# A change to a kernel

A Trainium2 kernel in Tile. Each change is traced through the code before it is run; then its result is given, and at the end why.

## The inputs

From the reference program:

~~~python
kernel_name = 'mk_adj_resnorm_d2_adj_256_068f74'
~~~

The reference program's inputs, by name, type and shape:

~~~text
x: float32 [2708, 256]
adj: float32 [2708, 2708]
L0_gnn_W1: float32 [64, 256]
L0_gnn_W2: float32 [64, 64]
L0_gnn_W3: float32 [64, 256]
L0_gnn_U1: float32 [2, 256, 256]
L0_gnn_U2: float32 [2, 256, 256]
L0_gnn_ln_g: float32 [256]
L0_gnn_ln_b: float32 [256]
L1_gnn_W: float32 [4, 256, 64]
L1_gnn_a: float32 [4, 128, 1]
~~~

## The kernel

This version passes the check below. Parts that the changes do not touch are left out, as marked.

~~~python
from contextlib import ExitStack
import concourse.bass as bass
import concourse.tile as tile
from concourse import mybir
from concourse.masks import make_identity
from concourse._compat import with_exitstack
F32 = mybir.dt.float32
BF16 = mybir.dt.bfloat16
I32 = mybir.dt.int32
AF = mybir.ActivationFunctionType
ALU = mybir.AluOpType
AX = mybir.AxisListType
PSUM = bass.MemoryType.PSUM
P = 128
TOP_P = 0.9
LN_EPS = 1e-5
NEG_SLOPE = 0.2
CHUNK = 512
CHUNKS_0, SORTED_0 = 16, 56
CHUNKS_1, SORTED_1 = 28, 48
SEGS = 7
GUESS = (-15.51493, 1.904322, -0.01908268)
STEP = (0.8376, 6.606, 0.9177, 3.68, 3.28)
JUMP = (0.665, 13.0, 0.2)
NARROW = 26.0
SPEND_BETWEEN, SPEND_1 = 7, (7, 6, 7, 7, 6, 7)
HELD, WAITING = 6, 4
LN2 = 0.6931471805599453
Z_LOW, Z_HIGH = 1e-25, 1e30
@with_exitstack
def kernel_body(
    ctx: ExitStack,
    tc: tile.TileContext,
    x: bass.AP,
    adj: bass.AP,
    adjT: bass.AP,
    w1T: bass.AP,
    w2T: bass.AP,
    w3T: bass.AP,
    u1T: bass.AP,
    u2T: bass.AP,
    ln_g: bass.AP,
    ln_b: bass.AP,
    gat_w: bass.AP,
    gat_a: bass.AP,
    out: bass.AP,
):
    nc = tc.nc
    N, D = x.shape
    DA = w1T.shape[1]
    STEPS = u1T.shape[0]
    H, _, FO = gat_w.shape
    DC = D // P
    NT = (N + P - 1) // P
    rows = [P] * 16 + [110] * 6
    assert sum(rows) == N and len(rows) == NT
    off = [sum(rows[:t]) for t in range(NT + 1)]
    chunks = [(c, min(CHUNK, N - c)) for c in range(0, N, CHUNK)]
    HT = NT // 2
    groups = []
    for t in range(NT):
        if groups and len(groups[-1]) < 4 and rows[groups[-1][0]] == rows[t]:
            groups[-1].append(t)
        else:
            groups.append([t])
    assert STEPS == 2 and DC == 2 and DA == 64 and H * FO == D
    const = ctx.enter_context(tc.tile_pool(name="const", bufs=1))
    small = ctx.enter_context(tc.tile_pool(name="small", bufs=4))
    def by_tile(dst, src, nt0=0, nt1=NT):
        t = nt0
        while t < nt1:
            u = t
            while u < nt1 and rows[u] == rows[t]:
                u += 1
            nc.sync.dma_start(
                dst[: rows[t], t - nt0 : u - nt0, :],
                src[off[t] : off[u]].rearrange("(t p) d -> p t d", p=rows[t]),
            )
            t = u
    xe = const.tile([P, NT, D + 1], F32, name="xe")
    nc.gpsimd.memset(xe[:, :, D : D + 1], 1.0)
    wx = const.tile([P, DC, D + 2 * H], F32, name="wx")
    ident = const.tile([P, P], F32, name="ident")
    make_identity(nc, ident)
    offdiag = const.tile([P, P], F32, name="offdiag")
    nc.vector.tensor_scalar(offdiag, ident, -1.0, 1.0, op0=ALU.mult, op1=ALU.add)
    minus_half = const.tile([P, 1], F32, name="minus_half")
    nc.gpsimd.memset(minus_half, -0.5)
    sb, tj, s_src = (const.tile([P, NT, H], F32, name=k) for k in ("sb", "tj", "s_src"))
    kept = ctx.enter_context(tc.tile_pool(name="kept", bufs=1, space=bass.MemoryType.DRAM))
    vd = [kept.tile([P, D], F32, name=f"v_{t}") for t in range(NT)]
    bad = const.tile([1, 1], I32, name="bad")
    g_sb = const.tile([P, D], F32, name="g_sb")
    b_sb = const.tile([P, D], F32, name="b_sb")
    nc.scalar.dma_start(g_sb, ln_g.partition_broadcast(P))
    nc.scalar.dma_start(b_sb, ln_b.partition_broadcast(P))
    LATE = 2
    x_late = const.tile([P, LATE, D], F32, name="x_late")
    engines = {nc.tensor.engine, nc.scalar.engine, nc.vector.engine, nc.gpsimd.engine}
    def load_x(dst):
        step = 4
        for t0 in range(0, NT, step):
            by_tile(dst[:, t0:, 0:D], x, t0, min(t0 + step, NT))
    def layernorm(dst, src, m):
        st = small.tile([P, 6], F32, name="ln_st")
        nc.vector.bn_stats(st[:m], src)
        mv = small.tile([P, 2], F32, name="ln_mv")
        nc.vector.bn_aggr(mv[:m], st[:m])
        ve = small.tile([P, 1], F32, name="ln_ve")
        nc.gpsimd.tensor_scalar(ve[:m], mv[:m, 1:2], LN_EPS, None, op0=ALU.add)
        rs = small.tile([P, 1], F32, name="ln_rs")
        nc.gpsimd.tensor_tensor(rs[:m], ve[:m], minus_half[:m], op=ALU.pow)
        nc.vector.tensor_scalar(
            dst, src, mv[:m, 0:1], rs[:m], op0=ALU.subtract, op1=ALU.mult
        )
    def sources(t, pool, room):
        m = rows[t]
        tp = room()
        for c in range(DC):
            nc.tensor.transpose(tp[:, c, :m], xe[:m, t, c * P : (c + 1) * P], ident[:m, :m])
        xT = pool.tile([P, DC, P], F32, name="xT")
        nc.scalar.copy(xT[:, :, :m], tp[:, 0:DC, :m])
        yield
        wp = room().rearrange("p a b -> p (a b)")
        for c in range(DC):
            nc.tensor.matmul(
                wp[:m, : D + 2 * H], xT[:, c, :m], wx[:, c, :],
                start=(c == 0), stop=(c == DC - 1),
            )
        nc.scalar.activation(sb[:m, t, :], wp[:m, D : D + H], AF.Exp)
        nc.scalar.activation(tj[:m, t, :], wp[:m, D : D + H], AF.Exp, scale=NEG_SLOPE - 1.0)
        nc.scalar.copy(s_src[:m, t, :], wp[:m, D + H : D + 2 * H])
        vt = pool.tile([P, D], F32, name="cs")
        for h in range(H):
            cols = slice(h * FO, (h + 1) * FO)
            nc.scalar.activation(
                vt[:m, cols], wp[:m, cols], AF.Copy, scale=sb[:m, t, h : h + 1]
            )
        nc.sync.dma_start(vd[t][:m], vt[:m])
    def norms(t, xt):
        m = rows[t]
        hh = xe[:m, t, 0:D]
        for last in range(2):
            st = small.tile([P, 6], F32, name="ln_st")[:m]
            mv = small.tile([P, 2], F32, name="ln_mv")[:m]
            nc.vector.bn_stats(st, hh)
            nc.vector.bn_aggr(mv, st)
            yield
            ve = small.tile([P, 1], F32, name="ln_ve")[:m]
            rs = small.tile([P, 1], F32, name="ln_rs")[:m]
            nc.gpsimd.tensor_scalar(ve, mv[:, 1:2], LN_EPS, None, op0=ALU.add)
            nc.gpsimd.tensor_tensor(rs, ve, minus_half[:m], op=ALU.pow)
            yield
            nc.vector.tensor_scalar(
                hh, hh, mv[:, 0:1], rs, op0=ALU.subtract, op1=ALU.mult
            )
            yield
            if not last:
                nc.gpsimd.tensor_mul(hh, hh, g_sb[:m])
                nc.gpsimd.tensor_add(hh, hh, b_sb[:m])
                nc.gpsimd.tensor_add(hh, hh, xt[:m])
                yield
    GT = 8
    spans = [list(range(g, min(g + GT, NT))) for g in range(0, NT, GT)]
    GW = GT * rows[0]
    assert all(rows[t] == rows[span[0]] for span in spans for t in span)
    shared = [
        kept.tile([len(span) * H, rows[span[0]]], F32, name=f"shared{g}")
        for g, span in enumerate(spans)
    ]
    line = const.tile([GT * H, P], F32, name="line")
    def share(g, tr):
        span, m = spans[g], rows[spans[g][0]]
        k = len(span) * H
        nc.tensor.transpose(
            tr[:k, 0, :m],
            s_src[:m, span[0] : span[-1] + 1, :].rearrange("p t h -> p (t h)"), ident[:m, :m],
        )
        nc.scalar.activation(line[:k, :m], tr[:k, 0, :m], AF.Exp, scale=1.0 - NEG_SLOPE)
        nc.sync.dma_start(shared[g], line[:k, :m])
    def spread(g, r):
        lines = shared[g].rearrange("(t h) m -> h t m", h=H)
        n = len(spans[g]) * rows[spans[g][0]]
        for k in range(2):
            for h in range(2):
                nc.sync.dma_start(
                    r[k][:, h, :n].rearrange("p (t m) -> p t m", t=len(spans[g])),
                    lines[2 * k + h].partition_broadcast(P),
                )
    def room(pool):
        return [
            pool.tile([P, N], F32, name="e")[:, : 2 * GW].rearrange("p (h i) -> p h i", h=2)
            for _ in range(2)
        ]
    def turned(e, m, n, pool, ps, copy):
        grp = groups[n]
        tr = ps.tile([P, 4, P], F32, name="tr")
        for q, t in enumerate(grp):
            nc.tensor.transpose(
                tr[: rows[t], q, :m], e[:m, off[t] : off[t + 1]], ident[:m, :m]
            )
        eT = pool.tile([P, 4, P], F32, name="eT")
        k = rows[grp[0]]
        copy(eT[:k, : len(grp), :m], tr[:k, : len(grp), :m])
        return eT
    def weigh(acc, ahead, m, value, turn_next, between=None):
        for n, grp in enumerate(groups):
            eT, ahead = ahead, turn_next(n + 1)
            for q, t in enumerate(grp):
                nc.tensor.matmul(
                    acc, eT[: rows[t], q, :m], value(t),
                    start=(t == 0), stop=(t == NT - 1),
                )
            if between:
                between(n)
        return ahead
    def general_layer0():
        with ExitStack() as l0:
            rowp = l0.enter_context(tc.tile_pool(name="rowp", bufs=2))
            w0 = l0.enter_context(tc.tile_pool(name="w0", bufs=1))
            w1_sb = w0.tile([P, DC, DA], F32, name="w1_sb")
            w3_sb = w0.tile([P, DC, DA], F32, name="w3_sb")
            w2_sb = w0.tile([P, DA], F32, name="w2_sb")
            u_sb = w0.tile([P, STEPS, 2, DC, D], F32, name="u_sb")
            load_x(xe)
            nc.scalar.dma_start(w1_sb, w1T.rearrange("(c p) e -> p c e", p=P))
            nc.scalar.dma_start(w3_sb, w3T.rearrange("(c p) e -> p c e", p=P))
            for s in range(STEPS):
                nc.scalar.dma_start(w2_sb[s * DA : (s + 1) * DA, :], w2T)
            for s in range(STEPS):
                for k, u in enumerate((u1T, u2T)):
                    nc.scalar.dma_start(u_sb[:, s, k], u[s].rearrange("(c p) e -> p c e", p=P))
            NB = 24
            halves = w0.tile([P, NB], F32, name="halves")
            for k in range(NB):
                nc.gpsimd.memset(halves[:, k : k + 1], 2.0 ** (-k))
            keep = l0.enter_context(tc.tile_pool(name="keep", bufs=1))
            ep = l0.enter_context(tc.tile_pool(name="ep", bufs=2))
            wk = l0.enter_context(tc.tile_pool(name="wk", bufs=1))
            tpp = l0.enter_context(tc.tile_pool(name="tpp", bufs=4))
            adjp = l0.enter_context(tc.tile_pool(name="adjp", bufs=2))
            ps_lg = l0.enter_context(tc.tile_pool(name="ps_lg", bufs=2, space=PSUM))
            ps_tr = l0.enter_context(tc.tile_pool(name="ps_tr", bufs=2, space=PSUM))
            ps_ac = l0.enter_context(tc.tile_pool(name="ps_ac", bufs=2, space=PSUM))
            ps_sm = l0.enter_context(tc.tile_pool(name="ps_sm", bufs=2, space=PSUM))
            qT = keep.tile([P, N], F32, name="qT")
            kT = keep.tile([P, N], F32, name="kT")
            xf1 = keep.tile([P, NT, D], F32, name="xf1")
            xa1 = keep.tile([P, NT, D], F32, name="xa1")
            rinv = keep.tile([P, NT], F32, name="rinv")
            def project(s, t, src):
                m = rows[t]
                lo, hi = s * DA, (s + 1) * DA
                tp = ps_sm.tile([P, DC, P], F32, name="sm")
                for c in range(DC):
                    nc.tensor.transpose(tp[:, c, :m], src[:m, c * P : (c + 1) * P], ident[:m, :m])
                xT = rowp.tile([P, DC, P], F32, name="xT")
                nc.scalar.copy(xT[:, :, :m], tp[:, :, :m])
                pj = ps_sm.tile([P, 3, P], F32, name="sm")
                for n, w in enumerate((w1_sb, w3_sb)):
                    for c in range(DC):
                        nc.tensor.matmul(
                            pj[lo:hi, n, :m], w[:, c, :], xT[:, c, :m],
                            start=(c == 0), stop=(c == DC - 1),
                        )
                h1 = rowp.tile([P, P], F32, name="h1")
                nc.scalar.copy(h1[lo:hi, :m], pj[lo:hi, 0, :m])
                nc.scalar.copy(kT[lo:hi, off[t] : off[t + 1]], pj[lo:hi, 1, :m])
                nc.tensor.matmul(
                    pj[lo:hi, 2, :m], w2_sb[lo:hi, :], h1[lo:hi, :m], start=True, stop=True
                )
                nc.scalar.copy(qT[lo:hi, off[t] : off[t + 1]], pj[lo:hi, 2, :m])
            def scores(s, t):
                m = rows[t]
                lo, hi = s * DA, (s + 1) * DA
                e = ep.tile([P, N], F32, name="e")
                for c0, w in chunks:
                    lg = ps_lg.tile([P, CHUNK], F32, name="lg")
# ... lines 279 to 283 left out
                nmx = small.tile([P, 1], F32, name="nmx")
                nc.vector.tensor_reduce(nmx[:m], e[:m], axis=AX.X, op=ALU.max, negate=True)
                z = small.tile([P, 1], F32, name="z")
                nc.scalar.activation(e[:m], e[:m], AF.Exp, bias=nmx[:m], accum_out=z[:m])
                tau = small.tile([P, 1], F32, name="tau")
                nc.vector.tensor_scalar(tau[:m], z[:m], TOP_P, None, op0=ALU.mult)
                return e, tau
            def top_p(t, e, tau):
                m = rows[t]
                cand = small.tile([P, 1], F32, name="cand")
                mass = small.tile([P, 1], F32, name="mass")
                hit = small.tile([P, 1], F32, name="hit")
                nc.vector.memset(cand, 2.0 ** (-15 + 8))
                def evaluate():
                    scr = wk.tile([P, N], F32, name="scr")
                    nc.vector.scalar_tensor_tensor(
                        scr[:m], e[:m], cand[:m], e[:m],
                        op0=ALU.is_ge, op1=ALU.mult, accum_out=mass[:m],
                    )
# ... lines 303 to 313 left out
                bits = small.tile([P, NB], F32, name="bits")
# ... lines 315 to 332 left out
                same = wk.tile([P, N], BF16, name="same")
                n_same = small.tile([P, 1], F32, name="n_same")
# ... lines 335 to 338 left out
                ntheta = small.tile([P, 1], F32, name="ntheta")
                nc.vector.tensor_scalar(ntheta[:m], theta[:m], -1.0, None, op0=ALU.mult)
                rth = small.tile([P, 1], F32, name="rth")
                nc.vector.reciprocal(rth[:m], theta[:m])
                above = small.tile([P, 1], F32, name="above")
# ... lines 344 to 346 left out
                need = small.tile([P, 1], F32, name="need")
# ... lines 348 to 350 left out
                count = wk.tile([P, N], F32, name="scr")
# ... lines 352 to 361 left out
                rden = small.tile([P, 1], F32, name="rden")
                nc.vector.reciprocal(rden[:m], mass[:m])
                return rden
            def attend(t, e, rden, cur, dst):
                m = rows[t]
                ac = ps_ac.tile([P, CHUNK], F32, name="ac")
                def turn_next(n):
                    return turned(e, m, n, tpp, ps_tr, nc.scalar.copy) if n < len(groups) else None
                weigh(ac[:m, :D], turn_next(0), m, lambda j: cur[: rows[j], j, 0:D], turn_next)
                nc.scalar.activation(dst, ac[:m, :D], AF.Copy, scale=rden[:m])
            def walk(s, t, dst):
                m = rows[t]
                blk = adjp.tile([P, NT, P], F32, name="blk")
                by_tile(blk[:, :, :m], adjT[:, off[t] : off[t + 1]])
                cur, w = (xe, D + 1) if s == 0 else (xf1, D)
                ac = ps_ac.tile([P, CHUNK], F32, name="ac")
# ... lines 378 to 383 left out
                if s == 0:
                    rsum = small.tile([P, 1], F32, name="rsum")
                    nc.vector.tensor_scalar(rsum[:m], ac[:m, D : D + 1], 1.0, None, op0=ALU.add)
                    nc.vector.reciprocal(r, rsum[:m])
                own = rowp.tile([P, D], F32, name="own")
                nc.vector.tensor_add(own[:m], ac[:m, :D], cur[:m, t, 0:D])
                nc.vector.tensor_scalar(dst, own[:m], r, None, op0=ALU.mult)
            def finish(t, xf2, xa2):
                m = rows[t]
                terms = (xf1[:m, t, :], xa1[:m, t, :], xf2[:m], xa2[:m])
                yT = rowp.tile([P, STEPS * 2 * DC, P], F32, name="yT")
                for n in range(STEPS):
                    tp = ps_sm.tile([P, 2 * DC, P], F32, name="sm")
# ... lines 397 to 403 left out
                zp = ps_ac.tile([P, CHUNK], F32, name="ac")
# ... lines 405 to 411 left out
                hh = rowp.tile([P, D], F32, name="hh")
# ... lines 413 to 420 left out
            for s in range(STEPS):
                cur = xe if s == 0 else xa1
                ahead = scores(s, 0)
                for t in range(NT):
# ... lines 425 to 430 left out
                    else:
                        xf = rowp.tile([P, D], F32, name="xf2")
                        xa = rowp.tile([P, D], F32, name="xa2")
# ... lines 434 to 440 left out
            for t in range(NT):
                for _ in sources(t, rowp, lambda: ps_tr.tile([P, 4, P], F32, name="tr")):
                    pass
    def fast_layer0(ep, adjp):
        l0 = ExitStack()
        heldp, finp, rowp, w0, keep, sortp, tpp, wk = (
            l0.enter_context(tc.tile_pool(name=name, bufs=bufs))
# ... lines 448 to 452 left out
        ps_lg, ps_wk, ps_at, ps_tr = (
            l0.enter_context(tc.tile_pool(name=name, bufs=bufs, space=PSUM))
            for name, bufs in (("ps_lg", 2), ("ps_wk", 1), ("ps_at", 1), ("ps_tr", 2))
        )
        HN = N // 2
# ... lines 458 to 461 left out
        u_sb = w0.tile([P, 2, DC, STEPS, D], F32, name="u_sb")
        wkqk = w0.tile([P, DC, 3, DA], F32, name="wkqk")
        tmp = heldp.tile([P, D], F32, name="xa1")
        w1_raw = tmp[:, 0:P].rearrange("p (c e) -> p c e", c=DC)
        w2_sb = tmp[:DA, P : P + DA]
        w1_sb = heldp.tile([P, D], F32, name="xa1")[:DA].rearrange("p (c d) -> p c d", c=DC)
# ... lines 468 to 471 left out
        xm = keep.tile([P, NT, D], F32, name="xm")
# ... lines 473 to 476 left out
        def constant(name, value, width=1, pool=w0):
            c = pool.tile([P, width], F32, name=name)
            nc.gpsimd.memset(c, value)
            return c
# ... lines 481 to 485 left out
        place = w0.tile([P, 8], F32, name="place")
# ... lines 487 to 495 left out
        wants = const.tile([P, NT, SEGS], F32, name="wants")
        haves = const.tile([P, NT, SEGS], F32, name="haves")
        nc.gpsimd.memset(wants, 0.0)
        nc.gpsimd.memset(haves, 0.0)
        ba = keep.tile([P, NT, D], F32, name="ba")
        rinv = keep.tile([P, NT], F32, name="rinv")
        qT = keep.tile([P, N], F32, name="qT")
        dram = l0.enter_context(tc.tile_pool(name="dram", bufs=1, space=bass.MemoryType.DRAM))
        c1 = [dram.tile([P, D], F32, name=f"c1_{t}") for t in range(NT)]
        c2 = [dram.tile([P, D], F32, name=f"c2_{t}") for t in range(NT)]
        c3 = {t: dram.tile([P, D], F32, name=f"c3_{t}") for t in range(NT - WAITING)}
        kT = [wk.tile([P, HN], F32, name="junk"), keep.tile([P, HN], F32, name="kT1")]
        tr = ps_tr.tile([P, 4, P], F32, name="tr")
# ... lines 509 to 511 left out
        for c in range(DC):
            tr = ps_tr.tile([P, 4, P], F32, name="tr")
# ... lines 514 to 531 left out
        def turn(src, m, tp, copy, xT=None):
            if xT is None:
                xT = rowp.tile([P, DC, P], F32, name="xT")
            for c in range(DC):
                nc.tensor.transpose(
                    tp[:, c, :m], src[:m, c * P : (c + 1) * P], ident[:m, :m]
                )
            copy(xT[:, :, :m], tp[:, 0:DC, :m])
            return xT
        def scores(s, t):
            m = rows[t]
            cols = slice(off[t], off[t + 1])
            e = ep.tile([P, N], F32, name="e")
            halves = e.rearrange("p (h n) -> p h n", h=2)
            zp = small.tile([P, 3], F32, name="zp")
            for n, (c0, w) in enumerate(pieces):
                lg = ps_lg.tile([P, 2, CHUNK], F32, name="lg")
                for h in range(2):
                    part = slice(h * DA, (h + 1) * DA)
                    nc.tensor.matmul(
                        lg[:m, h, :w], qT[part, cols], kT[s][part, c0 : c0 + w],
                        start=True, stop=True,
                    )
# ... lines 555 to 566 left out
        def new(name, m):
            return small.tile([P, 1], F32, name=name)[:m]
        def tally(t, e, rth, func, name):
            m = rows[t]
            acc = new(name, m)
            junk = wk.tile([P, HN], F32, name="junk").bitcast(BF16)
            nc.scalar.activation(
                junk[:m], e[:m], func, scale=rth, bias=minus1[:m], accum_out=acc
            )
            return acc
# ... lines 577 to 608 left out
        def bound(t, e, z, tau, rth, sign, over):
# ... lines 610 to 626 left out
            scr = wk.tile([P, N], F32, name="scr")
# ... lines 628 to 633 left out
        def candidates(s, t, src):
            m = rows[t]
            size = -(-N // parts[s])
            cand = sortp.tile([P, CHUNKS_1, 8], F32, name="cand")[:m, : parts[s]]
            for n in range(parts[s]):
                if n == parts[s] // 2:
                    yield
                nc.vector.max(cand[:, n, :], src[:m, n * size : min(N, (n + 1) * size)])
            return cand
        def settle(s, t, e, cand, tau):
# ... lines 644 to 648 left out
            work = sortp.tile([P, CHUNKS_1 * 8], F32, name="work")[:m, : parts[s] * 8]
            top = sortp.tile([P, SORTED_0], F32, name="top")[:m, :want]
# ... lines 651 to 654 left out
            sums = sortp.tile([P, SORTED_0], F32, name="sums")[:m, :want]
# ... lines 656 to 666 left out
            if s:
                yield
                need = new("need", m)
                upto = small.tile([P, SEGS], F32, name="upto")[:m]
# ... lines 671 to 684 left out
                few = sortp.tile([P, SEGS, 8], F32, name="few")[:m]
                none = sortp.tile([P, SEGS, 8], F32, name="none")[:m]
# ... lines 687 to 695 left out
                key = wk.tile([P, N], F32, name="scr")
# ... lines 697 to 706 left out
        def search(s, t):
            e, z, tau = yield from scores(s, t)
            if s:
                seen = yield from survey(t, e, z, tau)
                src, rest = bound(t, e, z, tau, *seen)
            else:
                src, rest = e, tau
            yield
            cand = yield from candidates(s, t, src)
            yield
            ready[t] = e, (yield from settle(s, t, e, cand, rest))
        def walks():
# ... lines 719 to 722 left out
            def load(s, t, j0, j1):
                m = rows[t]
                blk = adjp.tile([P, NT - HT, P], F32, name="blk")
                by_tile(blk[:, :, :m], adjT[:, off[t] : off[t + 1]], j0, j1)
                return blk
            ahead = load(*queue[0])
            for n, (s, t, j0, j1) in enumerate(queue):
# ... lines 730 to 736 left out
                if j0 == 0:
                    ac = ps_wk.tile([P, CHUNK], F32, name="walk")
                    if s and t >= NT - LATE:
                        ca = x_late[:, t - NT + LATE, :]
                    else:
                        ca = finp.tile([P, D], F32, name="ca", bufs=4)
                    if s:
                        cb = finp.tile([P, D], F32, name="cb")
                        nc.sync.dma_start(ca[:m], x[off[t] : off[t + 1], :])
                        nc.sync.dma_start(cb[:m], c2[t][:m])
                        if t in c3:
                            assert t in stored
                            held[t] = finp.tile([P, D], F32, name="cc")
# ... lines 750 to 761 left out
        def after_walk0(t, ac, ca):
            m = rows[t]
            unfinished.add(t)
            r = rinv[:m, t : t + 1]
            xf = rowp.tile([P, D + 1], F32, name="xf")
            nc.vector.tensor_add(xf[:m], ac[:m, : D + 1], xe[:m, t, :])
            nc.vector.reciprocal(r, xf[:m, D : D + 1])
            yield
            nc.gpsimd.tensor_scalar(xf[:m, :D], xf[:m, :D], r, None, op0=ALU.mult)
            nc.gpsimd.tensor_add(xm[:m, t, :], xf[:m, :D], ca[:m])
            unfinished.remove(t)
        pair = []
        def after_attention0(t, xa):
            m = rows[t]
            yield
            if t % 2 == 0:
                pair[:] = [rowp.tile([P, DC, 2 * P], F32, name="xT2", bufs=1)]
            both = pair[0]
            xT = both[:, :, m * (t % 2) : m * (t % 2 + 1)]
            tp = ps_tr.tile([P, 4, P], F32, name="tr")
            turn(xa, m, tp, nc.scalar.copy, xT)
            yield
            if t % 2:
                pj = ps_tr.tile([P, 4, P], F32, name="tr").rearrange("p a b -> p (a b)")
# ... lines 786 to 788 left out
        def terms1(t, xT):
            m = rows[t]
            cy = ps_tr.tile([P, 4, P], F32, name="tr").rearrange("p a b -> p (a b)")
            for c in range(DC):
                nc.tensor.matmul(
                    cy[:m], xT[:, c, :], u_sb[:, 0, c].rearrange("p s e -> p (s e)"),
                    start=(c == 0), stop=(c == DC - 1),
                )
            cs = rowp.tile([P, D], F32, name="cs")
            nc.scalar.copy(cs[:m], cy[:m, 0:D])
            nc.scalar.copy(xe[:m, t, 0:D], cy[:m, D : 2 * D])
            nc.gpsimd.dma_start(c1[t][:m], cs[:m])
        def terms2(t, xT):
            m = rows[t]
            cy = ps_tr.tile([P, 4, P], F32, name="tr").rearrange("p a b -> p (a b)")
            for c in range(DC):
                nc.tensor.matmul(
                    cy[:m], xT[:, c, :m], u_sb[:, 1, c].rearrange("p s e -> p (s e)"),
                    start=(c == 0), stop=(c == DC - 1),
                )
            cs = rowp.tile([P, D], F32, name="cs")
            nc.scalar.copy(cs[:m], cy[:m, 0:D])
            nc.scalar.copy(ba[:m, t, :], cy[:m, D : 2 * D])
            nc.gpsimd.dma_start(c2[t][:m], cs[:m])
        def finish(t, ac, ca, cb):
            m = rows[t]
            xt = xe[:m, t, 0:D]
            xw = rowp.tile([P, D], F32, name="xw")[:m]
            nc.vector.tensor_add(xw, ac[:m, :D], xm[:m, t, :])
            yield
            nc.scalar.activation(xw, xw, AF.Copy, scale=rinv[:m, t : t + 1])
            while t not in held:
                yield
            nc.gpsimd.tensor_add(xt, ca[:m], cb[:m])
            nc.gpsimd.tensor_add(xt, xt, xw)
            nc.gpsimd.tensor_add(xt, xt, held.pop(t)[:m])
            if t < NT - LATE:
                yield
                yield from norms(t, ca)
                yield from sources(t, rowp, lambda: ps_tr.tile([P, 4, P], F32, name="tr"))
        going, doing, unfinished, stored = [], [], set(), set()
        ready, held = {}, {}
        stream = walks()
        owed = [0]
        def advance(parts):
            for g in list(parts):
                if next(g, parts) is parts:
                    parts.remove(g)
        def slot(spend, begin=None):
            advance(going)
            if begin and begin[1] < NT:
                going.append(search(*begin))
                next(going[-1])
            advance(doing)
            owed[0] += spend
            while owed[0] > 0:
                owed[0] -= 1
                if next(stream, True):
                    break
        ahead = []
        def step(s, cur, spend):
            first = None
            for t in range(NT):
                m = rows[t]
                e, rden = ready[t]
                ac = ps_at.tile([P, CHUNK], F32, name="att")
                if s and t == NT - 2:
                    share(0, ps_tr.tile([P, 4, P], F32, name="tr"))
                if s and t == NT - 1:
                    ahead.extend(room(ep))
                    spread(0, ahead)
                def between(n):
                    last = n == len(groups) - 1
                    if last:
                        xa = heldp.tile([P, D], F32, name="xa1")
                        nc.scalar.activation(xa[:m], ac[:m, :D], AF.Copy, scale=rden)
                        if s and t in c3:
                            nc.gpsimd.dma_start(c3[t][:m], xa[:m])
                            stored.add(t)
                        elif s:
                            held[t] = xa
                        else:
                            doing.append(after_attention0(t, xa))
                    slot(spend[n], (s, t + 3) if n == len(groups) - 2 else None)
                def turn_next(n):
                    u = t + n // len(groups)
                    if u == NT:
                        return None
                    return turned(ready[u][0], rows[u], n % len(groups), tpp, ps_tr, nc.scalar.copy)
                first = weigh(
                    ac[:m, :D], first or turn_next(0), m,
                    lambda j: cur[: rows[j], j, 0:D], turn_next, between,
                )
                ready.pop(t)
        def layer1_weights():
            tmp = wk.tile([P, N], F32, name="scr")
            wg = tmp[:, 0 : DC * D].rearrange("p (c h o) -> p c h o", c=DC, h=H)
            ga = tmp[:, DC * D : DC * D + 2 * D].rearrange("p (h o) -> p h o", h=H)
            pr = tmp[:, DC * D + 2 * D : DC * D + 3 * D].rearrange("p (h o) -> p h o", h=H)
            for c in range(DC):
                nc.sync.dma_start(
                    wg[:, c], gat_w[:, c * P : (c + 1) * P, :].rearrange("h p o -> p h o")
                )
            nc.sync.dma_start(
                ga.rearrange("p h o -> p (h o)"),
                gat_a.rearrange("h o u -> (h o u)").partition_broadcast(P),
            )
            for c in range(DC):
                nc.gpsimd.tensor_copy(wx[:, c, 0:D], wg[:, c].rearrange("p h o -> p (h o)"))
                for k in range(2):
                    lo = FO * (1 - k)
                    nc.vector.tensor_mul(pr, wg[:, c], ga[:, :, lo : lo + FO])
                    nc.vector.tensor_reduce(
                        wx[:, c, D + k * H : D + (k + 1) * H], pr, axis=AX.X, op=ALU.add
                    )
        x_turned = ba.rearrange("p t d -> p (t d)")[:, : DC * N].rearrange(
            "p (c n) -> p c n", c=DC
        )
        for grp in groups:
            k = rows[grp[0]]
            w, c0 = k * len(grp), off[grp[0]]
            tp = ps_lg.tile([P, 2, CHUNK], F32, name="lg")
            for c in range(DC):
                for q, t in enumerate(grp):
                    nc.tensor.transpose(
                        tp[:, c, q * k : (q + 1) * k], xm[:k, t, c * P : (c + 1) * P],
                        ident[:k, :k],
                    )
            xT = x_turned[:, :, c0 : c0 + w]
            nc.scalar.copy(xT[:, 0, :], tp[:, 0, :w])
            nc.vector.tensor_copy(xT[:, 1, :], tp[:, 1, :w])
            pj = ps_lg.tile([P, 2, CHUNK], F32, name="lg")[:, 0]
            project(0, c0, w, pj, xT, nc.scalar.copy, nc.vector.tensor_copy)
        with tc.manual_schedule(engines=engines):
            for n in range(10):
                slot(0, (0, n // 4) if n in (0, 4, 9) else None)
                for t in range(n * NT // 10, (n + 1) * NT // 10):
                    terms1(t, x_turned[:, :, off[t] : off[t + 1]])
            layer1_weights()
            step(0, xm, [0] * len(groups))
            while doing:
                slot(SPEND_BETWEEN)
            for t in range(3):
                for n in range(6):
                    slot(SPEND_BETWEEN, None if n else (1, t))
                    if (t, n) == (2, 2):
                        break
            step(1, ba, SPEND_1)
            owed[0] = 0
            while doing:
                slot(NT)
        def verdict(pt):
            good = small.tile([P, 2, NT], F32, name="good")
            for s, r in enumerate(sorted_):
                z, nxt, most, above, left = facts[s]
                ok, more = good[:, s, :], small.tile([P, NT], F32, name="more")
                nc.vector.tensor_tensor(ok, most, nxt, op=ALU.is_le)
                nc.vector.scalar_tensor_tensor(
                    ok, nxt, 0.0, ok, op0=ALU.is_gt, op1=ALU.mult
                )
                if s:
                    nc.vector.tensor_tensor(wants, wants, haves, op=ALU.min)
                    nc.vector.tensor_reduce(more, wants, axis=AX.X, op=ALU.max)
                    nc.vector.scalar_tensor_tensor(
                        ok, more, 8.0, ok, op0=ALU.is_le, op1=ALU.mult
                    )
                    nc.vector.tensor_tensor(more, most, nxt, op=ALU.is_equal)
                    nc.vector.tensor_add(above, above, left)
                    nc.vector.tensor_scalar(above, above, float(r), None, op0=ALU.is_lt)
                    nc.vector.tensor_mul(more, more, above)
                    nc.vector.scalar_tensor_tensor(
                        ok, more, 0.0, ok, op0=ALU.is_equal, op1=ALU.mult
                    )
                    nc.vector.scalar_tensor_tensor(
                        ok, left, float(r), ok, op0=ALU.is_lt, op1=ALU.mult
                    )
                else:
                    nc.vector.tensor_add(more, above, left)
                    nc.vector.scalar_tensor_tensor(
                        ok, more, float(r), ok, op0=ALU.is_equal, op1=ALU.mult
                    )
                nc.vector.scalar_tensor_tensor(
                    ok, z, Z_LOW, ok, op0=ALU.is_gt, op1=ALU.mult
                )
                nc.vector.scalar_tensor_tensor(
                    ok, z, Z_HIGH, ok, op0=ALU.is_lt, op1=ALU.mult
                )
            total = small.tile([P, 1], F32, name="total")
            nc.vector.tensor_reduce(
                total, good.rearrange("p s t -> p (s t)"), axis=AX.X, op=ALU.add
            )
            nc.tensor.matmul(pt, total, ones, start=True, stop=True)
            nc.vector.tensor_scalar(
                bad, pt, -1.0, float(2 * NT * P), op0=ALU.mult, op1=ALU.add
            )
        l0.close()
        return ahead, verdict
    def layer1(ep, adjp, r=None, verdict=None):
        l1 = ExitStack()
        pp, rp, pj, keep = (
            l1.enter_context(tc.tile_pool(name=name, bufs=bufs))
            for name, bufs in (("pp", 2), ("rp", 1), ("pj", 2), ("keep1", 1))
        )
        ps_u = l1.enter_context(tc.tile_pool(name="ps_u", bufs=2, space=PSUM))
        ps_v = l1.enter_context(tc.tile_pool(name="ps_v", bufs=1, space=PSUM))
        first = list(range(GT, NT - 2)) + list(range(GT)) + [NT - 2, NT - 1]
        v = {}
        for t in reversed(first):
            v[t] = keep.tile([P, H, FO], F32, name=f"v{t}")
        def aux():
            return ps_u.tile([P, H, P], F32, name="aux")
        def neighbours(g, j):
            k = rows[j]
            i0, i1 = off[spans[g][0]], off[spans[g][-1] + 1]
            bar = adjp.tile([P, NT - HT, P], F32, name="blk")
            bar = bar.rearrange("p t d -> p (t d)")[:k, : i1 - i0]
            nc.sync.dma_start(bar, adjT[off[j] : off[j + 1], i0:i1])
            nc.scalar.activation(bar, bar, AF.Sign)
            if j in spans[g]:
                own = bar[:, off[j] - i0 : off[j + 1] - i0]
                nc.gpsimd.tensor_mul(own, own, offdiag[:k, :k])
                nc.gpsimd.tensor_add(own, own, ident[:k, :k])
            nc.scalar.activation(bar, bar, AF.Square)
            return bar
        def settle(g, t, val, den, u, last):
            m = rows[t]
            cols = slice(off[t] - off[spans[g][0]], off[t + 1] - off[spans[g][0]])
            for q in range(2):
                nc.tensor.transpose(u[:m, q, :], val[:, q, cols], ident)
            nc.tensor.transpose(u[:m, 2, :], den[:, cols], ident)
            rden = small.tile([P, H], F32, name="rden")
            nc.vector.reciprocal(
                rden[:m], u[:m, 2, :].rearrange("p (h o) -> p h o", h=H)[:, :, 0]
            )
            res = pp.tile([P, H, FO], F32, name="res", bufs=3)
            sums = u[:m, 0:2, :].rearrange("p q (h o) -> p (q h) o", h=2)
            if last:
                nc.vector.tensor_tensor(
                    res[:m], sums, rden[:m].unsqueeze(2).to_broadcast([m, H, FO]), op=ALU.mult
                )
            else:
                for h in range(H):
                    nc.scalar.activation(
                        res[:m, h, :], sums[:, h, :], AF.Copy, scale=rden[:m, h : h + 1]
                    )
            yield
            flat = res[:m].rearrange("p h o -> p (h o)")
            nc.gpsimd.tensor_add(flat, flat, xe[:m, t, 0:D])
            yield
            st = small.tile([P, 6], F32, name="ln_st")[:m]
            mv = small.tile([P, 2], F32, name="ln_mv")[:m]
            nc.vector.bn_stats(st, flat)
            nc.vector.bn_aggr(mv, st)
            ve = small.tile([P, 1], F32, name="ln_ve")[:m]
            rs = small.tile([P, 1], F32, name="ln_rs")[:m]
            nc.gpsimd.tensor_scalar(ve, mv[:, 1:2], LN_EPS, None, op0=ALU.add)
            nc.gpsimd.tensor_tensor(rs, ve, minus_half[:m], op=ALU.pow)
            yield
            o = pp.tile([P, D], F32, name="o")[:m]
            nc.vector.tensor_scalar(
                o, flat, mv[:, 0:1], rs, op0=ALU.subtract, op1=ALU.mult
            )
            nc.sync.dma_start(out[off[t] : off[t + 1], :], o)
        if r is None:
            share(0, aux())
            r = room(ep)
            spread(0, r)
        order = [
            (g, n, j) for g in range(len(spans))
            for n, j in enumerate(range(NT) if g else first)
        ]
        cuts = []
        for span in spans:
            gw = off[span[-1] + 1] - off[span[0]]
            cuts.append([(c, min(CHUNK, gw - c)) for c in range(0, gw, CHUNK)])
        targets, masks, probs, acc = {0: r}, {}, {}, {}
        def mask(n):
            if n < len(order):
                g, _, j = order[n]
                if g == 0:
                    nc.sync.dma_start(
                        v[j][: rows[j]].rearrange("p h o -> p (h o)"), vd[j][: rows[j]]
                    )
                masks[n] = neighbours(g, j)
        def weights(n):
            if n < len(order):
                g, _, j = order[n]
                k, gw = rows[j], off[spans[g][-1] + 1] - off[spans[g][0]]
                probs[n] = [pj.tile([P, GW], F32, name=f"pt{h}") for h in range(H)]
                bar = masks.pop(n)
                for h, pt in enumerate(probs[n]):
                    nc.vector.scalar_tensor_tensor(
                        pt[:k, :gw], targets[g][h // 2][:k, h % 2, :gw], tj[:k, j, h : h + 1],
                        bar, op0=ALU.max, op1=ALU.mult,
                    )
        def values(n, heads):
            g, at, j = order[n]
            k, at = rows[j], dict(start=(at == 0), stop=(at == NT - 1), skip_group_check=True)
            for c, (c0, w) in enumerate(cuts[g]):
                for h in heads:
                    q = h % 2
                    nc.tensor.matmul(
                        acc[h // 2][c][q * FO : (q + 1) * FO, :w],
                        v[j][:k, h, :], probs[n][h][:k, c0 : c0 + w], **at,
                    )
        def denominators(n):
            g, at, j = order[n]
            k, at = rows[j], dict(start=(at == 0), stop=(at == NT - 1), skip_group_check=True)
            for c, (c0, w) in enumerate(cuts[g]):
                for h in range(H):
                    nc.tensor.matmul(
                        acc[2][c][h * 32 : (h + 1) * 32, :w],
                        sb[:k, j, h : h + 1].to_broadcast([k, 32]),
                        probs[n][h][:k, c0 : c0 + w], **at,
                    )
            del probs[n]
        def prepared(t):
            yield from norms(t, x_late[:, t - NT + LATE, :])
            yield from sources(t, pp, aux)
        late = [prepared(t) for t in range(NT - LATE, NT)] if verdict else []
        rest, running = [], []
        mask(0)
        mask(1)
        weights(0)
        for n, (g, i, j) in enumerate(order):
            span = spans[g]
            mask(n + 2)
            for part in list(late):
                if next(part, late) is late:
                    late.remove(part)
            for part in list(running):
                if next(part, running) is running:
                    running.remove(part)
            if rest and i >= 2 and i % 2 == 0:
                running.append(settle(*rest.pop(0)[:4], aux(), False))
                next(running[-1])
            if i == NT // 2 and g + 1 < len(spans):
                share(g + 1, aux())
                if g % 2:
                    targets[g + 1] = room(ep)
                else:
                    targets[g + 1] = [rp.tile([P, 2, GW], F32, name=f"r{q}") for q in range(2)]
                spread(g + 1, targets[g + 1])
            if i == 0:
                acc = [
                    [ps_v.tile([P, CHUNK], F32, name=f"acc{k}_{c}") for c in range(len(cuts[g]))]
                    for k in range(3)
                ]
            weights(n + 1)
            last = i == NT - 1
            if last:
                val = pp.tile([P, 2, GW], F32, name="val")
                den = pp.tile([P, GW], F32, name="den")
            for k in range(2):
                values(n, (2 * k, 2 * k + 1))
                if last:
                    for c, (c0, w) in enumerate(cuts[g]):
                        copy = nc.scalar.copy if c == 0 else nc.vector.tensor_copy
                        copy(val[:, k, c0 : c0 + w], acc[k][c][:, :w])
            denominators(n)
            if last:
                for c, (c0, w) in enumerate(cuts[g]):
                    copy = nc.scalar.copy if c == 0 else nc.vector.tensor_copy
                    copy(den[:, c0 : c0 + w], acc[2][c][:, :w])
                assert not rest and not late
                rest = [(g, t, val, den) for t in span]
            if verdict and (g, i) == (1, 3 * NT // 4 + 1):
                verdict(aux()[0:1, 0, 0:1])
        homes = [ps_v.tile([P, CHUNK], F32, name=f"acc{k}_{c}") for k in range(2) for c in range(2)]
        while rest or running:
            for part in list(running):
                if next(part, running) is running:
                    running.remove(part)
            if rest:
                u = homes.pop(0).rearrange("p (h m) -> p h m", h=H) if homes else aux()
                running.append(settle(*rest.pop(0), u, True))
                next(running[-1])
        l1.close()
    with ExitStack() as both:
        adjp = both.enter_context(tc.tile_pool(name="adjp", bufs=3))
        ep = both.enter_context(tc.tile_pool(name="ep", bufs=3))
        left = fast_layer0(ep, adjp)
        with tc.manual_schedule(engines=engines):
            layer1(ep, adjp, *left)
    flag = nc.values_load(bad[0:1, 0:1])
    with tc.If(flag > 0):
        general_layer0()
        with ExitStack() as again:
            adjp = again.enter_context(tc.tile_pool(name="adjp", bufs=3))
            ep = again.enter_context(tc.tile_pool(name="ep", bufs=3))
            layer1(ep, adjp)
_ARGS = [
    ("x", "x", None),
    ("adj", "adj", None),
    ("adjT", "adj", (1, 0)),
    ("w1T", "L0_gnn_W1", (1, 0)),
    ("w2T", "L0_gnn_W2", (1, 0)),
    ("w3T", "L0_gnn_W3", (1, 0)),
    ("u1T", "L0_gnn_U1", (0, 2, 1)),
    ("u2T", "L0_gnn_U2", (0, 2, 1)),
    ("ln_g", "L0_gnn_ln_g", None),
    ("ln_b", "L0_gnn_ln_b", None),
    ("gat_w", "L1_gnn_W", None),
    ("gat_a", "L1_gnn_a", None),
]
_OUT = ((2708, 256), "float32")
def kernel(**inputs):
    import numpy as _np
    import concourse.bacc as _bacc
    import concourse.tile as _tile
    from concourse import mybir as _mybir
    from concourse.bass_utils import run_bass_kernel_spmd as _run
    nc = _bacc.Bacc("TRN2", target_bir_lowering=False, num_devices=1)
    arrays, args = {}, []
    for name, source, order in _ARGS:
        a = _np.asarray(inputs[source])
        a = _np.ascontiguousarray(a if order is None else a.transpose(order))
        arrays[f"in_{name}_dram"] = a
        args.append(
            nc.dram_tensor(
                f"in_{name}_dram", a.shape, _mybir.dt.from_np(a.dtype), kind="ExternalInput"
            ).ap()
        )
    shape, dtype = _OUT
    dt = _mybir.dt.from_np(_np.dtype(dtype))
    args.append(nc.dram_tensor("out_0_dram", shape, dt, kind="ExternalOutput").ap())
    with _tile.TileContext(nc) as tc:
        kernel_body(tc, *args)
    r = _run(nc, [arrays], core_ids=[0])
    return r.results[0]["out_0_dram"]
~~~

## The check

Each version is built for the chip and then run in the instruction-level simulator with its race detector on. The run must end, and the outputs must be finite and agree with the reference within bounds. A version can fail by a data race, a semaphore race, a deadlock, NaN or inf, wrong values, a read of memory that it has not written, or a refusal by the build. The simulator fills memory that was never written with NaN and refuses most reads of bytes that still belong to an earlier tile. Tile gives a tile its slot at its first write; tiles of one tag take their slots in the order in which the code first writes them, while other ready work may be reordered; a deadlock over slots is found when the kernel is built.

## Change 1, to the kernel above

~~~diff
--- before.py
+++ after.py
@@ -94,7 +94,7 @@
     b_sb = const.tile([P, D], F32, name="b_sb")
     nc.scalar.dma_start(g_sb, ln_g.partition_broadcast(P))
     nc.scalar.dma_start(b_sb, ln_b.partition_broadcast(P))
-    LATE = 2
+    LATE = 4
     x_late = const.tile([P, LATE, D], F32, name="x_late")
     engines = {nc.tensor.engine, nc.scalar.engine, nc.vector.engine, nc.gpsimd.engine}
     def load_x(dst):
@@ -991,7 +991,7 @@
         )
         ps_u = l1.enter_context(tc.tile_pool(name="ps_u", bufs=2, space=PSUM))
         ps_v = l1.enter_context(tc.tile_pool(name="ps_v", bufs=1, space=PSUM))
-        first = list(range(GT, NT - 2)) + list(range(GT)) + [NT - 2, NT - 1]
+        first = list(range(GT, NT - LATE)) + list(range(GT)) + list(range(NT - LATE, NT))
         v = {}
         for t in reversed(first):
             v[t] = keep.tile([P, H, FO], F32, name=f"v{t}")
@@ -1113,7 +1113,7 @@
         for n, (g, i, j) in enumerate(order):
             span = spans[g]
             mask(n + 2)
-            for part in list(late):
+            for part in late[: n + 1]:
                 if next(part, late) is late:
                     late.remove(part)
             for part in list(running):
~~~

### Trace

1. Hunks in order.
 - Hunk 1: `LATE` goes from 2 to 4. `x_late` becomes [128, 4, 256] F32. The tests `t >= NT - LATE` (walks) and `t < NT - LATE` (finish), the `late` list and the index `t - NT + LATE` all move with it.
 - Hunk 2: `first`, the source order of span 0, and with it the creation order of the `v{t}` tiles.
 - Hunk 3: generators in `late` start one per trip. This touches tags `ln_*` (small, 4 slots), `xT` and `cs` (pp, 2 slots) and `aux` (ps_u, 2 banks).

2. Ranges. NT = 22, so NT - LATE = 18. `first` = 8..17 (10), 0..7 (8), 18..21 (4): 22 entries, each tile once. Every j has a `v[j]`, and `start` at position 0 and `stop` at 21 hold. `x_late` indices are 0..3 for t = 18..21, inside the new shape. Shapes close.

3. Who writes `x_late[:, 0..1]` for the two new tiles? In walks, `ca = x_late[:, t - NT + LATE, :]` is followed by `nc.sync.dma_start(ca[:m], x[off[t] : off[t + 1], :])`, m = 110. `norms` reads `xt[:m]` with the same m. Written before read, under the same tile. Part of walks is left out; the printed load suffices for this.

4. Does finish still complete tiles 18 and 19? It adds `ca`, `cb`, `xw` and `held.pop(t)` into `xe[:m, t, 0:D]`, then skips norms and sources. `c3` covers t < 22 - WAITING = 18, so these tiles use `held[t] = xa` as before. `while doing: slot(NT)` drains them before layer1, so `prepared(18)` finds its input in `xe`. Closed.

5. Generator timing. `norms` yields four times in its first pass and three in its second; `sources` yields once. That is 8 yields, 9 calls. Generator k starts at n = k and ends at n = k + 8: n = 8, 9, 10, 11. `late[: n + 1]` copies the list, so removal is safe. At n = 8 the first is removed; later slices cover all that remain. `assert not rest and not late` at n = 21 holds.

6. Are `vd`, `tj`, `sb` for 18..21 produced before use? `mask(n + 2)` reaches position 18 at n = 16, after the store to `vd[18]` at n = 8. Position 21 is masked at n = 19, after its store at n = 11. `weights(n + 1)` reads `tj` for tile 18 at n = 17. The DMA read-after-write through DRAM needs a completion wait, as the Trainium skill's DMA page says; `vd` comes from a tile pool, where Tile inserts that wait. Closed.

7. Could four generators exhaust two `xT` slots under the manual order? At n = 7 generator 0 fills its xT. At n = 8 it is called first, reads xT in its matmuls and ends; only then does generator 1 fill the second. At n = 9 generator 1 reads before generator 2 takes slot 0. Each waited release is earlier in program order. Started together, four fills would have preceded any read; the staggered slice prevents that.

8. `ln_mv` and `ln_rs`: fills run g0, g1, g2, g3 at n = 0..3, then g0 again at n = 4, reusing a slot last read at n = 2. Generator 1's second fill at n = 5 follows its read at n = 3. Four slots suffice.

9. PSUM: each `aux` tile is written and read inside one call. At n = 8 `wp` of generator 0 and `tp` of generator 1 follow each other with their ACT reads already issued. At n = 11 the last `wp` precedes `share(1, aux())`. That share reads `s_src` tiles 8..15, all written in layer 0. `share(2)` in g = 1 reads 16..21, by then complete. No cycle, no unwritten read.

10. The fallback: `layer1(ep, adjp)` has `verdict=None`, so `late` is empty; `general_layer0` runs `sources` on all 22 tiles, so the new `first` finds every `vd`.

11. Space: `x_late` grows from 2048 to 4096 bytes per partition, held throughout. The buffer counts of heldp, finp, rowp, sortp and others are in left-out lines, so the total cannot be formed. The Trainium skill gives about 208 KiB usable, and printed large tiles (`xe` 22616, `xm` and `ba` 22528 each, `ep` 3 × 10832, `adjp` 3 × 5632) already use much of it. A refusal remains possible, not shown.

12. Weighing: no order, slot or index fault follows. The riskiest new access is the `xT` rotation among four generators, closed by `for part in late[: n + 1]:`. The residual is 2 KiB of SBUF. A pass is forecast.

Verdict before the run: it passes the check (chance of passing: 83 in 100).

### Result

The version passed the check. It also gave the right result on a Trainium2 chip.

## Why change 1 passed

A near version deadlocked:

~~~text
DeadlockException: Deadlock detected!
Tile xT_11017 (needed by I-11018, InstTensorCopy from kernel.py::122) is waiting for a slot of tag 'xT' (without tag= or offset=, a tile's tag is its name) of pool 'pp' (bufs=2); all of that tag's slots are held by xT_11007, xT_11012.
Tile aux_11055 (needed by I-11056, InstMatmult from kernel.py::126) is waiting for a slot of tag 'aux' (without tag= or offset=, a tile's tag is its name) of pool 'ps_u' (bufs=2); all of that tag's slots are held by aux_11014, aux_11019.
[cut]
~~~

From that version to this one:

~~~diff
--- before.py
+++ after.py
@@ -1114,5 +1114,5 @@
             span = spans[g]
             mask(n + 2)
-            for part in list(late):
+            for part in late[: n + 1]:
                 if next(part, late) is late:
                     late.remove(part)
~~~

It could most easily have broken in the rotation of `xT` in `pp` (bufs=2) and `aux` in `ps_u` (bufs=2), now shared by four `prepared` generators. `sources` fills `xT`, yields, and reads it only on its next call. Each generator takes nine calls; the eighth fills, the ninth reads. With `late[: n + 1]` generator k fills at n = k + 7 and reads at n = k + 8. In each trip the older generator comes first in the list, so its matmuls are written before the younger one's fill, and at most two `xT` tiles are live.

With `list(late)` all four fill at n = 7. The message fits: `xT_11017`, the third by its spacing, finds both slots held by `xT_11007` and `xT_11012`. Its copy cannot run, so `aux_11014`, likely its transposed input, stays held; `aux_11019`, likely the fourth's, does too. `aux_11055`, needed by an `InstMatmult`, is likely generator 0's `wp` at n = 8, whose matmuls would free the first `xT`. That closes the cycle. The rule, from the message and the check: a tile waits for a slot until the holder's readers have run, and tiles of one tag are first written in code order, so generator 0's `wp` comes after all four `tp` tiles. With LATE = 2 two generators matched two slots.

The trace in hindsight. Step 7 decided it: it named the `xT` rotation, counted the fill at n = 7 and the read at n = 8, and saw that together "four fills would have preceded any read", which the near version's message bears out. Step 8 is off by one trip for `ln_rs`: its trip numbers hold for `ln_mv`, while `ln_rs` is filled on the second call, at n = 1 to 4 and again from n = 5, after generator 0's read at n = 2. Four slots still suffice. Recounted: nine calls, ends at n = 8 to 11, 22 entries in `first`, `x_late` from 2048 to 4096 bytes. Step 9 took up the two `aux` banks, without tying them to a stuck `xT` copy. Step 11 left SBUF space open because pool counts are left out; the build settles that it fits. Steps 3 and 4 leaned on partly left-out walks, and the pass and the chip run agree with them. The fallback in step 10 is not known to have run.

To carry over. When more generators share a tag whose tile is filled before a yield and read after it, count how many fills come before the first read in written order and compare that with `bufs`; staggering their starts can keep the count within the slots.
